# A change to a kernel

A Trainium2 kernel in Tile for eight cores. Each change is traced through the code before it is run; then its result is given, and at the end why.

## The inputs

From the reference program:

~~~python
kernel_name = 'mk_adj_resnorm_d2_adj_r2_e45fdf'
~~~

The reference program's inputs, by name, type and shape, before any split over the cores:

~~~text
x: bfloat16 [64, 128, 128]
adj: bfloat16 [64, 128, 128]
L0_gnn_widths: bfloat16 [20]
L0_gnn_offsets: bfloat16 [20]
L0_gnn_w_in2f: bfloat16 [128, 128]
L0_gnn_fw1: bfloat16 [20, 128]
L0_gnn_fb1: bfloat16 [128]
L0_gnn_fw2: bfloat16 [128, 128]
L0_gnn_fb2: bfloat16 [128]
L0_gnn_ow1: bfloat16 [128, 128]
L0_gnn_ob1: bfloat16 [128]
L0_gnn_ow2: bfloat16 [128, 128]
L0_gnn_ob2: bfloat16 [128]
L1_gnn_W: bfloat16 [128, 128]
L1_gnn_b: bfloat16 [128]
~~~

## The kernel

This version passes the check below. Parts that the changes do not touch are left out, as marked.

~~~python
import math
import concourse.bass as bass
import concourse.tile as tile
from concourse import mybir
from concourse.replica_groups import PhysicalAddress, get_dma_mask_from_physical, logical_to_physical_core_id
F32 = mybir.dt.float32
BF16 = mybir.dt.bfloat16
I16 = mybir.dt.int16
I32 = mybir.dt.int32
ACT = mybir.ActivationFunctionType
ALU = mybir.AluOpType
P = 128
B = 8
NS = 7
NO = 16
R = 20
LOG2 = math.log(2.0)
SQ = math.sqrt(math.pi) / 2
EPS = 1e-5
MAGIC = 1.5 * 2.0**23
CORES = [list(range(8))]
NC_ = 4
PE, AC, DV, PO = "pe", "act", "dve", "pool"
SLOTS = {"a": 1, "h": 2, "w": 2, "t": 4, "q": 1, "S": 3, "Z": 3}
HOP = {PE: 196, AC: 174, DV: 160, PO: 80}
class Plan:
    def __init__(self):
        self.ops, self.writers, self.tiles, self.rows, self.held = [], {}, {}, {}, {}
    def op(self, eng, cost, reads, writes, fn, tile=None, at=0, bias=0, row=None):
# ... lines 30 to 33 left out
        deps = [w for r in reads for w in self.writers.get(r, ())]
        deps += [w for r in writes for w in self.writers.get(r, ())]
        self.ops.append(dict(eng=eng, cost=cost, deps=sorted(set(deps)), fn=fn, at=at, tile=tile, bias=bias, prev=prev, keys=list(reads) + list(writes)))
# ... lines 37 to 40 left out
    def order(self):
        ops = self.ops
# ... lines 43 to 99 left out
def kernel(tc, ins, outs):
# ... lines 101 to 104 left out
    with tc.sbuf_pool(name="const", bufs=1) as cp, \
         tc.sbuf_pool(name="work", bufs=1) as wp, \
         tc.psum_pool(name="psum", bufs=1) as pp:
        def sb(name, shape, dt=BF16):
            return cp.tile(shape, dt, name=name)
# ... lines 110 to 112 left out
        prm = sb("prm", [R, P + 2])
        sp.dma_start(out=A[:, 0:4, :], in_=adj[:, 0:4, :])
        act.dma_start(out=A[:, 4:8, :], in_=adj[:, 4:8, :])
        sp.dma_start(out=prm[:, 0:P], in_=ins["L0_gnn_fw1"])
        sp.dma_start(out=prm[:, P:P + 1], in_=ins["L0_gnn_widths"].unsqueeze(1))
        sp.dma_start(out=prm[:, P + 1:P + 2], in_=ins["L0_gnn_offsets"].unsqueeze(1))
# ... lines 119 to 127 left out
        sp.dma_start(out=fb1[:], in_=ins["L0_gnn_fb1"].unsqueeze(1))
        sp.dma_start(out=fw2[:], in_=ins["L0_gnn_fw2"])
        sp.dma_start(out=rows[:, 0, :], in_=ins["L0_gnn_fb2"].unsqueeze(0))
        sp.dma_start(out=ow1[:], in_=ins["L0_gnn_ow1"])
        sp.dma_start(out=ob1[:], in_=ins["L0_gnn_ob1"].unsqueeze(1))
        sp.dma_start(out=ow2[:], in_=ins["L0_gnn_ow2"])
        sp.dma_start(out=rows[:, 1, :], in_=ins["L0_gnn_ob2"].unsqueeze(0))
        sp.dma_start(out=Wn[:], in_=ins["L1_gnn_W"])
        sp.dma_start(out=rows[:, 2, :], in_=ins["L1_gnn_b"].unsqueeze(0))
        ones = sb("ones", [P, P])
        avg = sb("avg", [P, P])
        ident = sb("ident", [P, P])
        halfpi = sb("halfpi", [P, 1], F32)
        zc = sb("zc", [P, 1], F32)
        epsc = sb("epsc", [P, 1], F32)
        mhalf = sb("mhalf", [P, 2], F32)
        nl = sb("nl", [P, 2, P])
# ... lines 145 to 151 stand in the diff
        KHI = K32[:].bitcast(BF16).rearrange("p (n t) -> p n t", t=2)
        c128 = sb("c128", [P, B, NS], I16)
        iotaS = sb("iotaS", [P, P, NS])
        tri = sb("tri", [P, P])
# ... lines 156 to 160 left out
        scl = sb("scl", [120, 1], F32)
        nbias = sb("nbias", [120, 1], F32)
        fw1_bd = sb("fw1_bd", [120, 6, P])
        AT = sb("AT", [P, B, P])
        ATf = AT[:].rearrange("p b i -> p (b i)")
# ... lines 166 to 169 left out
        dx = sb("dx", [P, 10, R, 6])
        sn = sb("sn", [P, 56], F32)
        YR = sb("YR", [P, B, 2, P])
        XT = sb("XT", [P, B, P])
        FT = sb("FT", [120, 10, P])
        fb1f = sb("fb1f", [P, 1], F32)
# ... lines 176 to 179 left out
        S0 = sb("S0", [P, 1])
        FB = sb("FB", [P, B, P])
        neg = sb("neg", [P, B, P])
        negc = sb("negc", [P, 1], F32)
# ... lines 184 to 194 stand in the diff
        OH = sb("OH", [P, B, P, NS])
        CW = sb("CW", [P, P])
        YC = sb("YC", [P, B, P])
        M = sb("M", [P, B, P])
# ... lines 199 to 209 left out
        ovc = sb("ovc", [P, 5], F32)
        ovb = sb("ovb", [P, 4])
        jrow = sb("jrow", [P, P], I16)
        OHJ = sb("OHJ", [P, B, P])
        ZO = sb("ZO", [P, P])
# ... lines 215 to 226 stand in the diff
        brow = sb("brow", [P, 2, P])
        rn = sb("rn", [P, B], F32)
        crow = sb("crow", [P, P])
        orow = sb("orow", [P, P])
        N = 2 * P
        EV = [sb(f"EV{c}", [P, 8, N]) for c in range(NC_)]
        AG = sb("AG", [P, NC_, N])
        ZW = sb("ZW", [P, P])
        ZT = sb("ZT", [P, P])
        T = {}
        pl = Plan()
        half = [pp.tile([P, 512], F32, name=f"half{k}") for k in range(2)]
        def ps(key, tag, shape=None, dt=F32):
# ... lines 240 to 245 left out
            T[key] = pp.tile(list(shape), dt, name=key.replace(".", "_"), tag=tag, bufs=SLOTS[tag])
            return T[key]
        def work(key, tag, shape, dt=BF16, bufs=4):
            T[key] = wp.tile(list(shape), dt, name=key.replace(".", "_"), tag=tag, bufs=SLOTS.get(tag, bufs))
# ... lines 250 to 252 left out
        def add(eng, cost, reads, writes, tile=None, at=0, bias=0, row=None):
            def deco(fn):
                pl.op(eng, cost, reads, writes, fn, tile, at, bias, row)
                return fn
            return deco
        def warm(t, n):
            for k in range(n):
                pe.matmul(t[:], lhsT=ones[:], rhs=ones[:].unsqueeze(1).to_broadcast([P, 4, P]), start=True, stop=True)
        for key, cost, fn in (
            ("ones", 141, lambda: dve.memset(ones[:], 1.0)),
            ("sel0", 385, lambda: dve.memset(sel6[:], 0.0)),
# ... lines 264 to 270 stand in the diff
            ("d80", 39, lambda: dve.memset(d8[:], 0.0)),
            ("FB", 335, lambda: dve.memset(FB[:], 0.0)),
            ("dr0", 39, lambda: dve.memset(dr[:], 0.0)),
        ):
            pl.op(DV, cost, [], [key], fn, bias=1e6 if key == "ones" else 0 if key in ("FB", "dr0") else 20000)
        for key, cost, fn in (
            ("ident", 238, lambda: pool.affine_select(out=ident[:], in_=ones[:], pattern=[[-1, P]], compare_op=ALU.is_equal,
# ... lines 278 to 286 left out
            ("tri", 238, lambda: pool.affine_select(out=tri[:], in_=ones[:], pattern=[[1, P]], compare_op=ALU.is_gt,
# ... lines 288 to 290 left out
            ("fb1f", 124, lambda: pool.tensor_copy(out=fb1f[:], in_=fb1[:])),
# ... lines 292 to 294 left out
        ):
            b = {"ident": 1e6, "K16": 9e5, "c128": 8e5, "iotaS": 7e5}.get(key, 0)
            pl.op(PO, cost, ["ones"], [key], fn, at={"fb1f": 6500, "ob1f": 9000}.get(key, 450), bias=b)
        @add(AC, 1283, [], ["sinld"], bias=1e6)
        def _():
            act.preload_act_table(ACT.Sin)
            act.dma_start(out=X[:], in_=ins["x"].rearrange("b i c -> i b c"))
        @add(DV, 131, ["ident"], ["selR"], bias=30000)
        def _():
            dve.tensor_copy(out=selR[:], in_=ident[0:R, 0:R].unsqueeze(2).to_broadcast([R, R, 6]))
        @add(DV, 131, ["ident", "sel0"], ["sel6"], bias=30000)
        def _():
            dve.tensor_copy(
                out=sel6[:].rearrange("p (a b) -> p a b", b=121)[:, :, 0:120].rearrange("p a (r u) -> p a r u", u=6)[:, :, :, 0],
                in_=ident[0:R, 0:R].unsqueeze(1).to_broadcast([R, 6, R]))
        ps("psw", "q")
        for h in range(2):
            @add(PE, 428 if h else 428 + 5 * 427, ["ident"] + (["psT"] if h else []), ["psT", f"psT{h}"], at=3600 if h else 650,
                 tile=("w", "psT") if h == 0 else None, bias=1e6)
            def _(h=h):
                if h == 0:
                    ps("psT", "w", (P, B, P), BF16)
                    warm(T["psw"], 5)
                for b in range(4 * h, 4 * h + 4):
                    pe.transpose(T["psT"][:, b, :], A[:, b, :], ident[:])
            @add(AC, 478, [f"psT{h}", "psT"], [f"AT{h}"], bias=1e6)
            def _(h=h):
                act.copy(out=AT[:, 4 * h:4 * h + 4, :], in_=T["psT"][:, 4 * h:4 * h + 4, :])
        for k in range(2):
            @add(PE, 330, ["sel6"], [f"psBD{k}"], at=4000, tile=("h", f"psBD{k}"))
            def _(k=k):
                t = ps(f"psBD{k}", "h")
                for u in range(3 * k, 3 * k + 3):
                    pe.matmul(t[0:120, (u % 3) * P:(u % 3 + 1) * P], lhsT=sel6[:, u * 120:(u + 1) * 120],
                              rhs=prm[:, 0:P], start=True, stop=True)
            @add(DV, 465, [f"psBD{k}"], [f"fw1{k}"])
            def _(k=k):
                dve.tensor_copy(out=fw1_bd[:, 3 * k:3 * k + 3, :].rearrange("p u g -> p (u g)"), in_=T[f"psBD{k}"][0:120, 0:3 * P])
        @add(PE, 350, ["AT0", "AT1", "selR", "ident"], ["psM"], at=5500, tile=("t", "psM"))
        def _():
            t = ps("psM", "t")
# ... lines 336 to 357 stand in the diff
                sl = slice(512 * h, 512 * h + 512)
                dve.scalar_tensor_tensor(out=KHI[:, sl, 1], in0=ATf[:, sl], scalar=5.0, in1=ATf[:, sl],
                                         op0=ALU.is_lt, op1=ALU.mult)
            @add(DV, 808, [f"K32{h}"], [f"K8{h}"])
            def _(h=h):
                for b in range(4 * h, 4 * h + 4):
                    dve.max(out=K8[:, b, :], in_=K32[:, b * P:(b + 1) * P])
        @add(DV, 98, ["K80", "K81", "d80"], ["d8"])
        def _():
            dve.tensor_scalar(out=d8[:, 0:56].rearrange("p (b s) -> p b s", s=NS), in0=K8h[:, :, 0:NS, 1], scalar1=0.0,
                              scalar2=None, op0=ALU.max)
        @add(DV, 381, ["d8"], ["dx"])
        def _():
            dve.tensor_copy(out=dx[:], in_=d8[:].rearrange("p (g u) -> p g u", u=6).unsqueeze(2).to_broadcast([P, 10, R, 6]))
        @add(AC, 1040, ["AT0", "AT1", "sinld", "halfpi"], ["SR"])
        def _():
            act.activation(YR[:, :, 1, :], AT[:], ACT.Sin, bias=halfpi[:], scale=-math.pi / 10)
        @add(AC, 233 + 1283, ["d8", "SR"], ["sn", "derf"], bias=1000)
        def _():
            act.activation(sn[:], d8[:, 0:56], ACT.Sin, bias=halfpi[:], scale=-math.pi / 10)
            act.preload_act_table(ACT.Derivative_Erf)
        for g, (g0, g1) in enumerate(((0, 4), (4, 8), (8, 10))):
            @add(PE, mm(128 * (g1 - g0)) + (427 * 3 if g == 0 else 0), ["dx", "ident"], [f"psD{g}"], tile=("h", f"psD{g}"))
            def _(g=g, g0=g0, g1=g1):
                t = ps(f"psD{g}", "h")
                if g == 0:
                    warm(t, 1)
                for q in range(g0, g1):
                    pe.matmul(t[0:120, (q - g0) * P:(q - g0 + 1) * P], lhsT=dx[:, q, :, :].rearrange("p r u -> p (r u)"),
                              rhs=ident[:], start=True, stop=True)
            @add(AC, 365 if g == 2 else 700, [f"psD{g}", "scl", "derf"], [f"FT{g}"] + ([] if g < 2 else []))
            def _(g=g, g0=g0, g1=g1):
                act.activation(FT[:, g0:g1, :].rearrange("p g n -> p (g n)"), T[f"psD{g}"][0:120, 0:(g1 - g0) * P],
                               ACT.Derivative_Erf, bias=nbias[:], scale=scl[:])
        @add(AC, 1283, ["FT0", "FT1", "FT2"], ["spld"])
        def _():
            act.preload_act_table(ACT.Softplus)
        @add(PE, 860, ["ident"], ["psX"], at=5500, tile=("w", "psX"))
        def _():
            t = ps("psX", "w", (P, B, P), BF16)
            for b in range(B):
                pe.transpose(t[:, b, :], X[:, b, :], ident[:])
        @add(AC, 904, ["psX"], ["XT"])
        def _():
            act.copy(out=XT[:], in_=T["psX"][:])
        for h in range(2):
            @add(PE, 428, ["XT"], [f"psY{h}"], at=6000, tile=("aw"[h], f"psY{h}"))
            def _(h=h):
                t = ps(f"psY{h}", "aw"[h])
                for b in range(4):
                    pe.matmul(t[:, b * P:(b + 1) * P], lhsT=XT[:, 4 * h + b, :], rhs=w_in[:], start=True, stop=True)
            @add(DV, 602, [f"psY{h}"], [f"Y{h}"])
            def _(h=h):
                dve.tensor_copy(out=YR[:, 4 * h:4 * h + 4, 0, :], in_=T[f"psY{h}"][:].rearrange("p (b f) -> p b f", f=P))
        @add(DV, 185, ["K80", "K81", "c128"], ["idx2"])
        def _():
            dve.tensor_tensor(out=idx2[:], in0=K8l[:, :, 0:NS, 0].unsqueeze(2).to_broadcast([P, B, 2, NS]),
                              in1=c128[:].unsqueeze(2).to_broadcast([P, B, 2, NS]), op=ALU.subtract)
# ... lines 416 to 424 left out
            def _(b=b):
                pool.tensor_tensor(out=YW[:, b, :, :], in0=YR[:, b, 0:1, :].to_broadcast([P, NS, P]),
                                   in1=w2[:, b, 0, :].unsqueeze(2).to_broadcast([P, NS, P]), op=ALU.mult)
# ... lines 428 to 433 left out
        for key, t, w, row, at in (("crow", crow, fw2, 0, 7500), ("orow", orow, ow2, 1, 9500)):
            @add(PE, 330, ["nl0", "nl1", "ones"], ["ps" + key], at=at, tile=("t", "ps" + key))
            def _(key=key, w=w, row=row):
                psC = ps("ps" + key, "t")
# ... lines 438 to 440 left out
            @add(AC, 158, ["ps" + key], [key + "h"])
            def _(key=key, t=t):
                act.copy(out=t[:], in_=T["ps" + key][:, 0:P])
            @add(DV, 202, [key + "h", "ps" + key], [key])
            def _(key=key, t=t):
                dve.tensor_tensor(out=t[64:128, :], in0=T["ps" + key][64:128, 0:P], in1=t[64:128, :], op=ALU.subtract)
        @add(PE, 60, ["fw10", "FT2"], ["psZ"], tile=("t", "psZ"))
        def _():
            pe.matmul(ps("psZ", "t")[:, 0:1], lhsT=fw1_bd[:, 2, :], rhs=FT[:, 9, 0:1], start=True, stop=True)
        @add(AC, 145, ["psZ", "spld", "fb1f"], ["S0"])
        def _():
            act.activation(S0[:], T["psZ"][:, 0:1], ACT.Softplus, bias=fb1f[:], scale=SQ)
        @add(PE, 115, ["S0", "crow", "avg"], ["psZ2"], tile=("t", "psZ2"))
        def _():
            t = ps("psZ2", "t")
            pe.matmul(t[:, 0:P], lhsT=avg[:], rhs=crow[:], start=True, stop=False)
            pe.matmul(t[:, 0:P], lhsT=S0[:, 0:1].to_broadcast([P, P]), rhs=fw2[:], start=False, stop=True)
        @add(AC, 158, ["psZ2"], ["CW"])
        def _():
            act.copy(out=CW[:], in_=T["psZ2"][:, 0:P])
        @add(DV, 602, ["CW", "Y0", "Y1"], ["YC"])
        def _():
            dve.tensor_tensor(out=YC[:], in0=YR[:, :, 0, :], in1=CW[:].unsqueeze(1).to_broadcast([P, B, P]), op=ALU.mult)
        @add(DV, 335, ["AT0", "AT1"], ["M"])
        def _():
            dve.tensor_scalar(out=M[:], in0=AT[:], scalar1=0.0, scalar2=None, op0=ALU.is_equal)
        span = [(u // 2, (0, 4) if u % 2 == 0 else (4, NS)) for u in range(2 * B)]
        for u, (b, (s0, s1)) in enumerate(span):
# ... lines 469 to 471 left out
            @add(PE, mm(n * P), ["fw10", "fw11"] + [f"FT{min(q // 24, 2)}" for q in qs], [f"pH{u}"], tile=("h", f"pH{u}"), row="pH")
            def _(u=u, qs=qs):
                t = ps(f"pH{u}", "h")
                for k, q in enumerate(qs):
                    pe.matmul(t[:, k * P:(k + 1) * P], lhsT=fw1_bd[:, q % 6, :], rhs=FT[:, q // 6, :], start=True, stop=True)
            @add(AC, 145 + 106 * n, [f"pH{u}", "fb1f", "spld"], [f"S{u}"], tile=("S", f"S{u}"), row="S")
            def _(u=u, n=n):
                t = work(f"S{u}", "S", [P, 512])
                act.activation(t[:, 0:n * P], T[f"pH{u}"][:, 0:n * P], ACT.Softplus, bias=fb1f[:], scale=SQ)
            @add(PE, mm(2 * n * P), [f"S{u}", "crow", "avg"], [f"pW{u}"], tile=("w", f"pW{u}"), row="pW")
            def _(u=u, n=n):
                t = ps(f"pW{u}", "w")
                pe.matmul(t[:, 0:n * P], lhsT=avg[:], rhs=crow[:].unsqueeze(1).to_broadcast([P, n, P]), start=True, stop=False)
                for s in range(n):
                    pe.matmul(t[:, s * P:(s + 1) * P], lhsT=T[f"S{u}"][:, s * P:(s + 1) * P], rhs=fw2[:], start=False,
                              stop=(s == n - 1))
            @add(DV, 69 + 134 * n, [f"pW{u}", f"YW{b}"], [f"Z{u}"], tile=("Z", f"Z{u}"), row="Z")
            def _(u=u, b=b, n=n, s0=s0, s1=s1):
                t = work(f"Z{u}", "Z", [P, 4, P])
                dve.tensor_tensor(out=t[:, 0:n, :], in0=T[f"pW{u}"][:, 0:n * P].rearrange("p (s f) -> p s f", f=P),
                                  in1=YW[:, b, s0:s1, :], op=ALU.mult)
            @add(PE, mm(n * P) + (115 if u % 4 == 3 else 0), [f"Z{u}", f"OH{b}"] + (["YC", "M"] if u % 4 == 3 else []), [f"psA{c}"],
                 tile=("a", f"psA{c}") if u % 4 == 0 else None, row="psA")
            def _(u=u, b=b, c=c, k=k, n=n, s0=s0):
                if u % 4 == 0:
                    ps(f"psA{c}", "a")
                t = T[f"psA{c}"]
                for s in range(n):
                    pe.matmul(t[:, k * P:(k + 1) * P], lhsT=T[f"Z{u}"][:, s, :], rhs=OH[:, b, :, s0 + s],
                              start=(u % 4 == 0 and s == 0), stop=False)
                if u % 4 == 3:
                    for kk in range(2):
# ... lines 504 to 510 stand in the diff
            @add(DV, 263, [f"K8{b // 4}"], ["KO"])
            def _(b=b):
                dve.scalar_tensor_tensor(out=KO[:, b, :], in0=K32[:, b * P:(b + 1) * P], scalar=K8[:, b, 7:8],
                                         in1=K32[:, b * P:(b + 1) * P], op0=ALU.is_lt, op1=ALU.mult)
        for d in range(len(pl.ops) - B, len(pl.ops)):
            pl.ops[d]["deps"] = [x for x in pl.ops[d]["deps"] if x < len(pl.ops) - B]
        @add(DV, 77, ["K80", "K81"], ["O8a"])
        def _():
            dve.max(out=O8[:, 0:8], in_=K8[:, :, 7])
        @add(DV, 1135, ["KO"], ["O8b"])
        def _():
            dve.max(out=O8[:, 8:16], in_=KO[:].rearrange("p b i -> p (b i)"))
        for k, o8 in enumerate(("O8a", "O8b")):
            @add(DV, 77, [o8], [f"ov{k}"])
            def _(k=k):
                dve.tensor_scalar(out=ov[:, 8 * k:8 * k + 8], in0=OHI[:, 8 * k:8 * k + 8, 1], scalar1=0.0, scalar2=0.0,
                                  op0=ALU.is_gt, op1=ALU.add, accum_out=cnt[:, k:k + 1])
        @add(DV, 70, ["ov0", "ov1"], ["cntb"])
        def _():
            dve.tensor_copy(out=cntb[:], in_=cnt[:])
        @add(DV, 77, ["ov0", "ov1"], ["big0"])
        def _():
            dve.tensor_scalar(out=big[:].rearrange("p k s -> p (k s)"), in0=ov[:], scalar1=-1000.0, scalar2=1000.0,
                              op0=ALU.mult, op1=ALU.add)
# ... lines 535 to 546 stand in the diff
        @add(PE, 60, ["cntb", "ffb", "ones"], ["psFl"], tile=("t", "psFl"))
        def _():
            t = ps("psFl", "t")
            for k, v in enumerate((cntb[:, 0:1], cntb[:, 1:2], ffb[:])):
                pe.matmul(t[:, 0:1], lhsT=ones[:], rhs=v, start=(k == 0), stop=(k == 2))
        @add(DV, 77, ["psFl"], ["nf"])
        def _():
            dve.tensor_scalar(out=nf[:], in0=T["psFl"][:, 0:1], scalar1=P + 0.5, scalar2=None, op0=ALU.is_lt)
        @add(DV, 77, ["psFl"], ["flag"])
        def _():
            dve.tensor_scalar(out=flag[:], in0=T["psFl"][:, 0:1], scalar1=P + 0.5, scalar2=None, op0=ALU.is_gt)
        def dense():
# ... lines 559 to 600 stand in the diff
            pe.matmul(psS[:, 0:1], lhsT=tri[:], rhs=cntb[:, 0:1], start=True, stop=False)
            pe.matmul(psS[:, 0:1], lhsT=tri[:], rhs=cntb[:, 1:2], start=False, stop=False)
            pe.matmul(psS[:, 1:2], lhsT=tri[:], rhs=cntb[:, 0:1], start=False, stop=False)
            pe.matmul(psS[:, 1:2], lhsT=tri[:], rhs=cntb[:, 1:2], start=False, stop=False)
            pe.matmul(psS[:, 1:2], lhsT=ident[:], rhs=cntb[:, 0:1], start=False, stop=True)
        @add(DV, 85, ["psS", "big"], ["posb"])
        def _():
            dve.tensor_tensor(out=posb[:].rearrange("p (k s) -> p k s", s=8),
                              in0=T["psS"][:, 0:2].unsqueeze(2).to_broadcast([P, 2, 8]), in1=big[:], op=ALU.add)
        @add(DV, 1135, ["posb", "iotaO"], ["PS"])
        def _():
            dve.tensor_tensor(out=PS[:], in0=iotaO[:], in1=posb[:].unsqueeze(1).to_broadcast([P, P, NO]), op=ALU.is_equal)
        @add(DV, 77, ["O8a", "O8b"], ["cb"])
        def _():
            dve.tensor_single_scalar(out=cb[:], in_=O16[:, :, 0], scalar=896, op=ALU.bitwise_and)
        @add(DV, 77, ["O8a", "O8b"], ["vals0"])
        def _():
            dve.tensor_copy(out=vals[:, :, 0], in_=OHI[:, :, 1])
        @add(DV, 77, ["cb"], ["vals2"])
        def _():
            dve.tensor_copy(out=vals[:, :, 2], in_=cb[:])
        @add(DV, 85, ["cb"], ["vals1"])
        def _():
            dve.tensor_tensor(out=vals[:, :, 1], in0=O16[:, :, 0], in1=cb[:], op=ALU.subtract)
        @add(PE, 920, ["PS", "vals0", "vals1", "vals2", "vals3"], ["psV"], tile=("t", "psV"))
        def _():
            t = ps("psV", "t")
            for s in range(NO):
                pe.matmul(t[:, 0:4], lhsT=PS[:, :, s], rhs=vals[:, s, :], start=(s == 0), stop=(s == NO - 1))
        @add(DV, 69, ["psV"], ["ovc"])
        def _():
            dve.tensor_copy(out=ovc[:, 0:4], in_=T["psV"][:, 0:4])
# ... lines 633 to 651 stand in the diff
            pe.matmul(t[:, 0:P], lhsT=ovb[:, 2:3].to_broadcast([P, P]), rhs=ident[:], start=True, stop=False)
            pe.matmul(t[:, 0:P], lhsT=ovb[:, 3:4].to_broadcast([P, P]), rhs=ident[:], start=False, stop=True)
        @add(DV, 198, ["psJ"], ["jrow"])
        def _():
            dve.tensor_copy(out=jrow[:], in_=T["psJ"][:, 0:P])
        @add(DV, 602, ["jrow", "jcolx"], ["OHJ"])
        def _():
            dve.tensor_tensor(out=OHJ[:], in0=jcolx[:], in1=jrow[:].unsqueeze(1).to_broadcast([P, B, P]), op=ALU.is_equal)
        @add(PE, 900, ["OHJ", "Y0", "Y1", "SR"], ["psG"], tile=("t", "psG"))
        def _():
            t = ps("psG", "t")
            for b in range(B):
                pe.matmul(t[:, 0:2 * P], lhsT=OHJ[:, b, :], rhs=YR[:, b, :, :].rearrange("p t f -> p (t f)"),
                          start=(b == 0), stop=(b == B - 1))
        @add(AC, 158, ["psG"], ["YG"])
        def _():
            act.copy(out=YG[:], in_=T["psG"][:, 0:P])
        @add(DV, 263, ["psG", "iota", "ovc"], ["wov0"])
        def _():
            dve.scalar_tensor_tensor(out=sg[:], in0=iota[:, 0:P], scalar=ovc[:, 1:2], in1=T["psG"][:, P:2 * P],
                                     op0=ALU.is_equal, op1=ALU.mult, accum_out=wov[:])
        @add(DV, 70, ["wov0"], ["wov"])
        def _():
            dve.tensor_tensor(out=wov[:], in0=wov[:], in1=wov[:], op=ALU.mult)
# ... lines 676 to 693 stand in the diff
            pe.matmul(t[:, 0:P], lhsT=avg[:], rhs=crow[:], start=True, stop=False)
            pe.matmul(t[:, 0:P], lhsT=So[:], rhs=fw2[:], start=False, stop=True)
        @add(DV, 202, ["pWo", "YG"], ["ZO"])
        def _():
            dve.tensor_tensor(out=ZO[:], in0=T["pWo"][:, 0:P], in1=YG[:], op=ALU.mult)
        @add(PE, 60, ["ZO"], ["psZT"], tile=("t", "psZT"))
        def _():
            pe.transpose(ps("psZT", "t", (P, P), BF16), ZO[:], ident[:])
        @add(AC, 158, ["psZT"], ["ZT"])
        def _():
            act.copy(out=ZT[:], in_=T["psZT"])
        @add(PE, 60, ["ZT"], ["psZW"], at=9500, tile=("t", "psZW"))
        def _():
            pe.matmul(ps("psZW", "t")[:, 0:P], lhsT=ZT[:], rhs=ow1[:], start=True, stop=True)
        @add(AC, 158, ["psZW", "nf"], ["ZW"])
        def _():
            act.activation(ZW[:], T["psZW"][:, 0:P], ACT.Copy, scale=nf[:])
        @add(PO, 1849, ["rn", "ident"], ["DG"])
        def _():
            pool.tensor_tensor(out=DG[:], in0=ident[:].unsqueeze(1).to_broadcast([P, B, P]),
                               in1=rn[:].unsqueeze(2).to_broadcast([P, B, P]), op=ALU.mult)
        for h in range(4):
            @add(PE, mm(256), ["DG"], [f"psN{h}"], tile=("t", f"psN{h}"))
            def _(h=h):
                t = ps(f"psN{h}", "t")
                for b in range(2):
                    pe.matmul(t[:, b * P:(b + 1) * P], lhsT=A[:, 2 * h + b, :], rhs=DG[:, 2 * h + b, :], start=True, stop=True)
            @add(AC, 264, [f"psN{h}"], [f"AN{h}"])
            def _(h=h):
                act.copy(out=AN[:, 2 * h:2 * h + 2, :].rearrange("p b f -> p (b f)"), in_=T[f"psN{h}"])
        @add(PE, 120, ["ident", "ones"], ["psWT"], at=11000, tile=("t", "psWT"))
        def _():
            pe.transpose(ps("psWT", "t", (P, P), BF16), Wn[:], ident[:])
        @add(AC, 316, ["psWT"], ["WT2"])
        def _():
            act.copy(out=WT2[:, 0, :], in_=T["psWT"])
            act.activation(WT2[:, 1, :], T["psWT"], ACT.Copy, scale=0.01)
        @add(PE, 60, ["ones"], ["psB"], at=11000, tile=("t", "psB"))
        def _():
            pe.matmul(ps("psB", "t")[:, 0:P], lhsT=ones[0:1, :], rhs=rows[:, 2, :], start=True, stop=True)
        @add(AC, 316, ["psB"], ["brow"])
        def _():
            act.activation(brow[:, 0, :], T["psB"][:, 0:P], ACT.Copy, scale=0.5)
            act.activation(brow[:, 1, :], T["psB"][:, 0:P], ACT.Copy, scale=0.005)
# ... lines 738 to 758 left out
                def _():
                    rs = work(key + ".rs", "rs", [P, 2], F32)
                    act.activation(rs[:], T[key + ".mv"][:, :, 1], ACT.Sqrt, bias=epsc[:], scale=1.0)
# ... lines 762 to 781 left out
        for c in range(NC_):
# ... lines 783 to 791 left out
            def _(c=c):
                t = work(f"S2.{c}", "S2", [P, N])
                act.activation(t[:], T[f"ps2.{c}"][:, 0:N], ACT.Softplus, bias=ob1f[:], scale=1.0)
# ... lines 795 to 807 left out
            @add(PE, mm(N), [f"X1.{c}", f"AN{c}"], [f"psG1.{c}"], tile=(tg, f"psG1.{c}"))
            def _(c=c, lo=lo, tg=tg):
                t = ps(f"psG1.{c}", tg)
                for b in range(2):
                    pe.matmul(t[:, b * P:(b + 1) * P], lhsT=T[f"X1.{c}"][:, b, :], rhs=AN[:, lo + b, :], start=True, stop=True)
            @add(AC, 264, [f"psG1.{c}"], [f"G1.{c}"])
            def _(c=c):
                act.copy(out=work(f"G1.{c}", "G1", [P, N])[:], in_=T[f"psG1.{c}"][:, 0:N])
            @add(PE, 3 * mm(N), [f"G1.{c}", "WT2", "brow", "avg"], [f"psO.{c}", f"psOd.{c}"], tile=(tg, f"psO.{c}"))
            def _(c=c, tg=tg):
                t = ps(f"psO.{c}", tg)
                pe.matmul(t[:, 0:N], lhsT=avg[:], rhs=brow[:, 0:1, :].to_broadcast([P, 2, P]), start=True, stop=False)
# ... lines 820 to 823 left out
            @add(AC, 264, [f"psO.{c}"], [f"U.{c}"])
            def _(c=c):
                act.activation(work(f"U.{c}", "U", [P, N])[:], T[f"psO.{c}"][:, 0:N], ACT.Relu, scale=0.99)
            @add(PE, 5 * mm(N), [f"G1.{c}", f"X1.{c}", "WT2", "brow", "avg", f"psOd.{c}"], [f"psQ.{c}"], tile=("qhwa"[c], f"psQ.{c}"))
            def _(c=c, tw=tw):
                t = ps(f"psQ.{c}", "qhwa"[c])
                pe.matmul(t[:, 0:N], lhsT=avg[:], rhs=brow[:, 1:2, :].to_broadcast([P, 2, P]), start=True, stop=False)
                for b in range(2):
                    for q in range(2):
                        pe.matmul(t[64 * b:64 * b + 64, q * P:(q + 1) * P], lhsT=ident[:, q:P:2], rhs=T[f"X1.{c}"][:, b, :],
# ... lines 834 to 838 left out
            @add(PE, mm(N), [f"U.{c}", "ident"], [f"psQ.{c}"])
            def _(c=c):
                pe.matmul(T[f"psQ.{c}"][:, 0:N], lhsT=ident[:], rhs=T[f"U.{c}"][:], start=False, stop=True)
            def src2(c=c):
                return [T[f"psQ.{c}"][:, q * P:(q + 1) * P] for q in range(2)]
            def dst2(c=c):
                return EV[c][:, 0, :].rearrange("p (t f) -> p t f", f=P)
            norm(f"psQ.{c}", src2, dst2, False)
            apply(f"psQ.{c}", f"OUT.{c}", src2, dst2, c)
# ... lines 848 to 853 stand in the diff
        def send(c):
            for arm in tc.SwitchCoreId([EN.Pool, EN.SP]):
                rank = arm.logical % 8
                node = dict(node_id=arm.node_id_4)
# ... lines 858 to 863 left out
                else:
                    cc.wait_entry_barrier(synchronizes=[EV[c][:, 1:8, :]])
                    cc.wait_inc(cc.sems[c], sum(m.bit_count() for m in masks[1:]), acquire=[EV[c][:, 1:8, :]])
# ... lines 867 to 876 stand in the diff
~~~

## The check

Each version is built for the chip and then run in the instruction-level simulator with its race detector on. The run must end, and the outputs must be finite and agree with the reference within bounds. A version can fail by a data race, a semaphore race, a deadlock, NaN or inf, wrong values, a read of memory that it has not written, or a refusal by the build. The simulator fills memory that was never written with NaN and refuses most reads of bytes that still belong to an earlier tile. Tile gives a tile its slot at its first write; tiles of one tag take their slots in the order in which the code first writes them, while other ready work may be reordered; a deadlock over slots is found when the kernel is built. The race detector takes semaphore waits and drains, with what follows from them, as order. Queue order serves between TensorE's matmuls and transposes, except in the row-tile case below; on another engine it does not order a compute instruction's write after an earlier compute instruction's read, whatever the distance. It also counts as data races, when nothing orders them, two engines on one PSUM bank and 32-partition quadrant, reads included; two matmuls from different row tiles of one tiling mode into one bank and quadrant; and two Pool instructions in which different Q7 cores both read or both write the same 16 partitions, the cores being counted from each operand's start partition. A wait on an engine's compute instruction covers its earlier compute instructions. Most reads of SBUF or PSUM bytes last written under another tensor's name are refused, padding included.

## Change 1, to the kernel above

~~~diff
--- before.py
+++ after.py
@@ -145,7 +145,6 @@
         sel6 = sb("sel6", [R, 6 * 121])
         selR = sb("selR", [R, R, 6])
         d8 = sb("d8", [P, 60])
-        einv = sb("einv", [P, R], F32)
         hi = float(-0.69140625)
         K32 = sb("K32", [P, B * P], F32)
         K16 = K32[:].bitcast(I16).rearrange("p (n t) -> p n t", t=2)
@@ -184,11 +183,12 @@
         ffb = sb("ffb", [P, 1])
         nf = sb("nf", [P, 1], F32)
         flag = sb("flag", [P, 1], I32)
-        dr = sb("dr", [P, 66])
-        dxr = sb("dxr", [P, 11, R, 6])
-        FTr = sb("FTr", [120, 11, P])
-        wr = sb("wr", [P, 64], F32)
-        kr = sb("kr", [P, 64], F32)
+        dr = sb("dr", [P, 6])
+        dxr = sb("dxr", [P, R, 6])
+        yr = sb("yr", [P, P])
+        FTr = sb("FTr", [120, P])
+        wr = sb("wr", [P, 4], F32)
+        kr = sb("kr", [P, 4], F32)
         Sr = sb("Sr", [P, 512])
         Zr = sb("Zr", [P, 4, P])
         YW = sb("YW", [P, B, NS, P])
@@ -215,12 +215,9 @@
         OHI2 = sb("OHI2", [P, B * P])
         wov = sb("wov", [P, 1], F32)
         sg = sb("sg", [P, P])
-        dxo = sb("dxo", [P, R], F32)
-        FOT = sb("FOT", [P, R])
-        FO = sb("FO", [R, P])
+        FO = sb("FO", [120, P])
         So = sb("So", [P, P])
         YG = sb("YG", [P, P])
-        ro = sb("ro", [P, 2, R], F32)
         AN = sb("AN", [P, B, P])
         DG = sb("DG", [P, B, P])
         WT2 = sb("WT2", [P, 2, P])
@@ -264,7 +261,6 @@
             ("halfpi", 8, lambda: dve.memset(halfpi[:], math.pi / 2)),
             ("epsc", 8, lambda: dve.memset(epsc[:], EPS)),
             ("mhalf", 9, lambda: dve.memset(mhalf[:], -0.5)),
-            ("einv", 28, lambda: dve.memset(einv[:], math.exp(-1.0))),
             ("nl0", 141, lambda: dve.memset(nl[:, 0, :], hi)),
             ("nl1", 141, lambda: dve.memset(nl[:, 1, :], -LOG2 - hi)),
             ("avg", 141, lambda: dve.memset(avg[:], 1.0 / 64)),
@@ -336,22 +332,16 @@
             for b in range(B):
                 pe.matmul(t[:, b:b + 1], lhsT=AT[:, b, :], rhs=ones[:, 0:1], start=True, stop=True)
             pe.matmul(t[0:120, 8:10], lhsT=selR[:].rearrange("p r u -> p (r u)"), rhs=prm[:, P:P + 2], start=True, stop=True)
-            for k in range(2):
-                pe.matmul(t[:, 10 + k * R:10 + (k + 1) * R], lhsT=prm[:, P + k:P + k + 1].to_broadcast([R, P]),
-                          rhs=ident[0:R, 0:R], start=True, stop=True)
         @add(DV, 460, ["psM"], ["scl"])
         def _():
             t = T["psM"]
             dve.reciprocal(scl[:], t[0:120, 8:9])
             dve.tensor_scalar(out=scl[:], in0=scl[:], scalar1=math.sqrt(0.5), scalar2=None, op0=ALU.mult)
             dve.scalar_tensor_tensor(out=nbias[:], in0=t[0:120, 9:10], scalar=-1.0, in1=scl[:], op0=ALU.mult, op1=ALU.mult)
-        @add(DV, 500, ["psM"], ["ro", "rn"])
+        @add(DV, 80, ["psM"], ["rn"])
         def _():
             t = T["psM"]
-            dve.reciprocal(ro[:, 0, :], t[:, 10:10 + R])
             dve.reciprocal(rn[:], t[:, 0:B])
-            dve.tensor_copy(out=ro[:, 1, :], in_=t[:, 10 + R:10 + 2 * R])
-            dve.tensor_scalar(out=ro[:, 0, :], in0=ro[:, 0, :], scalar1=math.sqrt(0.5), scalar2=None, op0=ALU.mult)
         for h in range(2):
             @add(DV, 602, [f"AT{h}", "K16"], [f"K32{h}"])
             def _(h=h):
@@ -504,7 +494,7 @@
                         pe.matmul(t[:, kk * P:(kk + 1) * P], lhsT=YC[:, 2 * c + kk, :], rhs=M[:, 2 * c + kk, :], start=False,
                                   stop=(kk == 1))
             if u % 4 == 3:
-                @add(AC, 264, [f"psA{c}", "nf"], [f"AG{c}"])
+                @add(AC, 264, [f"psA{c}"], [f"AG{c}"])
                 def _(c=c):
                     act.activation(AG[:, c, :], T[f"psA{c}"][:, 0:N], ACT.Copy, scale=nf[:])
         for b in range(B):
@@ -535,12 +525,17 @@
         @add(DV, 85, ["big0", "iota8"], ["big"])
         def _():
             dve.tensor_tensor(out=big[:], in0=big[:], in1=iota8[:], op=ALU.add)
-        @add(DV, 335, ["AT0", "AT1"], ["negc"])
-        def _():
-            dve.tensor_scalar(out=neg[:], in0=AT[:], scalar1=0.0, scalar2=0.0, op0=ALU.is_lt, op1=ALU.add, accum_out=negc[:])
-        @add(DV, 77, ["negc"], ["negm"])
-        def _():
-            dve.tensor_scalar(out=negc[:], in0=negc[:], scalar1=0.5, scalar2=1024.0, op0=ALU.is_gt, op1=ALU.mult)
+        @add(PO, 4090, ["AT0", "AT1"], ["negc"], bias=8000)
+        def _():
+            pool.tensor_scalar(out=neg[:], in0=AT[:], scalar1=0.0, scalar2=0.0, op0=ALU.is_lt, op1=ALU.add)
+        @add(PE, 400, ["negc", "ones"], ["psNg"], tile=("t", "psNg"))
+        def _():
+            t = ps("psNg", "t")
+            for b in range(B):
+                pe.matmul(t[:, 0:1], lhsT=neg[:, b, :], rhs=ones[:, 0:1], start=(b == 0), stop=(b == B - 1))
+        @add(DV, 77, ["psNg"], ["negm"])
+        def _():
+            dve.tensor_scalar(out=negc[:], in0=T["psNg"][:, 0:1], scalar1=0.5, scalar2=1024.0, op0=ALU.is_gt, op1=ALU.mult)
         @add(DV, 77, ["negm", "ov1"], ["ffb"])
         def _():
             dve.scalar_tensor_tensor(out=ffb[:], in0=ov[:, 15:16], scalar=1024.0, in1=negc[:], op0=ALU.mult, op1=ALU.add)
@@ -559,42 +554,36 @@
             q = T["psw"]
             rv = nc.values_load(flag[0:1, 0:1], min_val=0, max_val=1)
             with tc.If(rv != 0):
-                with tc.For_i(0, 16, 1) as r:
-                    dve.tensor_copy(out=dr[:, 0:64].rearrange("p (b s) -> p b s", s=8), in_=AT[:, :, bass.ds(r * 8, 8)])
-                    dve.tensor_copy(out=dxr[:], in_=dr[:].rearrange("p (g u) -> p g u", u=6).unsqueeze(2).to_broadcast([P, 11, R, 6]))
-                    dve.tensor_scalar(out=kr[:], in0=dr[:, 0:64], scalar1=0.1, scalar2=MAGIC, op0=ALU.mult, op1=ALU.add)
-                    dve.tensor_scalar(out=kr[:], in0=kr[:], scalar1=MAGIC, scalar2=None, op0=ALU.subtract)
-                    dve.scalar_tensor_tensor(out=wr[:], in0=kr[:], scalar=-10.0, in1=dr[:, 0:64], op0=ALU.mult, op1=ALU.add)
-                    dve.tensor_scalar(out=wr[:], in0=wr[:], scalar1=-5.0, scalar2=5.0, op0=ALU.max, op1=ALU.min)
-                    dve.tensor_scalar(out=kr[:], in0=wr[:], scalar1=-1.0, scalar2=None, op0=ALU.mult)
-                    dve.tensor_tensor(out=wr[:], in0=wr[:], in1=kr[:], op=ALU.max)
-                    act.preload_act_table(ACT.Sin)
-                    act.activation(wr[:], wr[:], ACT.Sin, bias=halfpi[:], scale=-math.pi / 10)
-                    dve.scalar_tensor_tensor(out=kr[:], in0=dr[:, 0:64], scalar=5.0, in1=wr[:], op0=ALU.is_lt, op1=ALU.mult)
-                    dve.tensor_tensor(out=wr[:], in0=kr[:], in1=wr[:], op=ALU.mult)
-                    act.preload_act_table(ACT.Derivative_Erf)
-                    for g in range(0, 11, 4):
-                        n = min(4, 11 - g)
-                        for k in range(n):
-                            pe.matmul(q[0:120, k * P:(k + 1) * P], lhsT=dxr[:, g + k, :, :].rearrange("p r u -> p (r u)"),
-                                      rhs=ident[:], start=True, stop=True)
-                        act.activation(FTr[:, g:g + n, :].rearrange("p g n -> p (g n)"), q[0:120, 0:n * P], ACT.Derivative_Erf,
-                                       bias=nbias[:], scale=scl[:])
-                    act.preload_act_table(ACT.Softplus)
-                    for g in range(16):
+                with tc.For_i(0, B, 1) as b:
+                    with tc.For_i(0, P, 4) as i:
+                        dve.tensor_copy(out=dr[:, 0:4].unsqueeze(1), in_=AT[:, bass.ds(b, 1), bass.ds(i, 4)])
+                        dve.tensor_copy(out=yr[:].unsqueeze(1), in_=YR[:, bass.ds(b, 1), 0, :])
+                        dve.tensor_copy(out=dxr[:], in_=dr[:].unsqueeze(1).to_broadcast([P, R, 6]))
+                        dve.tensor_scalar(out=kr[:], in0=dr[:, 0:4], scalar1=0.1, scalar2=MAGIC, op0=ALU.mult, op1=ALU.add)
+                        dve.tensor_scalar(out=kr[:], in0=kr[:], scalar1=MAGIC, scalar2=None, op0=ALU.subtract)
+                        dve.scalar_tensor_tensor(out=wr[:], in0=kr[:], scalar=-10.0, in1=dr[:, 0:4], op0=ALU.mult, op1=ALU.add)
+                        dve.tensor_scalar(out=wr[:], in0=wr[:], scalar1=-5.0, scalar2=5.0, op0=ALU.max, op1=ALU.min)
+                        dve.scalar_tensor_tensor(out=wr[:], in0=wr[:], scalar=-1.0, in1=wr[:], op0=ALU.mult, op1=ALU.max)
+                        act.preload_act_table(ACT.Sin)
+                        act.activation(wr[:], wr[:], ACT.Sin, bias=halfpi[:], scale=-math.pi / 10)
+                        dve.scalar_tensor_tensor(out=kr[:], in0=dr[:, 0:4], scalar=5.0, in1=wr[:], op0=ALU.is_lt, op1=ALU.mult)
+                        dve.tensor_tensor(out=wr[:], in0=kr[:], in1=wr[:], op=ALU.mult)
+                        act.preload_act_table(ACT.Derivative_Erf)
+                        pe.matmul(q[0:120, 0:P], lhsT=dxr[:].rearrange("p r u -> p (r u)"), rhs=ident[:], start=True, stop=True)
+                        act.activation(FTr[:], q[0:120, 0:P], ACT.Derivative_Erf, bias=nbias[:], scale=scl[:])
+                        act.preload_act_table(ACT.Softplus)
                         for k in range(4):
-                            pe.matmul(q[:, k * P:(k + 1) * P], lhsT=fw1_bd[:, (4 * g + k) % 6, :], rhs=FTr[:, (4 * g + k) // 6, :],
-                                      start=True, stop=True)
+                            pe.matmul(q[:, k * P:(k + 1) * P], lhsT=fw1_bd[:, k, :], rhs=FTr[:], start=True, stop=True)
                         act.activation(Sr[:], q[:], ACT.Softplus, bias=fb1f[:], scale=SQ)
                         pe.matmul(q[:], lhsT=avg[:], rhs=crow[:].unsqueeze(1).to_broadcast([P, 4, P]), start=True, stop=False)
                         for k in range(4):
                             pe.matmul(q[:, k * P:(k + 1) * P], lhsT=Sr[:, k * P:(k + 1) * P], rhs=fw2[:], start=False, stop=(k == 3))
                         for k in range(4):
-                            dve.scalar_tensor_tensor(out=Zr[:, k, :], in0=q[:, k * P:(k + 1) * P], scalar=wr[:, 4 * g + k:4 * g + k + 1],
-                                                     in1=YR[:, g // 2, 0, :], op0=ALU.mult, op1=ALU.mult)
+                            dve.scalar_tensor_tensor(out=Zr[:, k, :], in0=q[:, k * P:(k + 1) * P], scalar=wr[:, k:k + 1],
+                                                     in1=yr[:], op0=ALU.mult, op1=ALU.mult)
                         for k in range(4):
                             pe.matmul(q[:, k:k + 1], lhsT=Zr[:, k, :], rhs=ones[:, 0:1], start=True, stop=True)
-                        dve.tensor_copy(out=FB[:, g // 2, bass.ds(r * 8 + 4 * (g % 2), 4)], in_=q[:, 0:4])
+                        dve.tensor_copy(out=FB[:, bass.ds(b, 1), bass.ds(i, 4)], in_=q[:, 0:4].unsqueeze(1))
         @add(PE, 130, ["cntb", "tri", "ident"], ["psS"], tile=("t", "psS"))
         def _():
             psS = ps("psS", "t")
@@ -633,19 +622,9 @@
         @add(DV, 69, ["psV"], ["ovb"])
         def _():
             dve.tensor_copy(out=ovb[:], in_=T["psV"][:, 0:4])
-        @add(DV, 150, ["ovc", "ro"], ["dxo0"])
-        def _():
-            dve.scalar_tensor_tensor(out=dxo[:], in0=ro[:, 1, :], scalar=ovc[:, 0:1], in1=ro[:, 0, :], op0=ALU.subtract,
-                                     op1=ALU.mult)
-        @add(DV, 90, ["dxo0"], ["dxo"])
-        def _():
-            dve.tensor_tensor(out=dxo[:], in0=dxo[:], in1=dxo[:], op=ALU.mult)
         @add(DV, 70, ["ovc"], ["ovc4"])
         def _():
             dve.tensor_tensor(out=ovc[:, 4:5], in0=ovc[:, 1:2], in1=ovc[:, 2:3], op=ALU.add)
-        @add(PO, 3529, ["dxo", "einv"], ["FOT"])
-        def _():
-            pool.tensor_tensor(out=FOT[:], in0=einv[:], in1=dxo[:], op=ALU.pow)
         @add(PE, 115, ["ovb", "ident"], ["psJ"], tile=("t", "psJ"))
         def _():
             t = ps("psJ", "t")
@@ -676,18 +655,20 @@
         @add(DV, 456, ["wov", "ovc4"], ["OHI2"])
         def _():
             dve.tensor_scalar(out=OHI2[:], in0=iota[:], scalar1=ovc[:, 4:5], scalar2=wov[:], op0=ALU.is_equal, op1=ALU.mult)
-        @add(PE, 60, ["FOT", "ident"], ["psF"], tile=("t", "psF"))
-        def _():
-            pe.transpose(ps("psF", "t", (P, P), BF16)[0:R, :], FOT[:], ident[:])
-        @add(DV, 131, ["psF"], ["FO"])
-        def _():
-            dve.tensor_copy(out=FO[:], in_=T["psF"][0:R, :])
+        @add(PE, 60, ["ovb", "ident"], ["psF"], tile=("t", "psF"))
+        def _():
+            pe.matmul(ps("psF", "t")[0:120, 0:P], lhsT=ovb[:, 0:1].to_broadcast([P, 120]), rhs=ident[:], start=True, stop=True)
+        @add(AC, 2 * 1283 + 264, ["psF", "spld", "scl"], ["FO"])
+        def _():
+            act.preload_act_table(ACT.Derivative_Erf)
+            act.activation(FO[:], T["psF"][0:120, 0:P], ACT.Derivative_Erf, bias=nbias[:], scale=scl[:])
+            act.preload_act_table(ACT.Softplus)
         @add(PE, 60, ["FO"], ["pHo"], tile=("t", "pHo"))
         def _():
-            pe.matmul(ps("pHo", "t")[:, 0:P], lhsT=prm[:, 0:P], rhs=FO[:], start=True, stop=True)
-        @add(AC, 251, ["pHo", "spld"], ["So"])
-        def _():
-            act.activation(So[:], T["pHo"][:, 0:P], ACT.Softplus, bias=fb1f[:], scale=1.0)
+            pe.matmul(ps("pHo", "t")[:, 0:P], lhsT=fw1_bd[:, 0, :], rhs=FO[:], start=True, stop=True)
+        @add(AC, 251, ["pHo", "spld", "fb1f"], ["So"])
+        def _():
+            act.activation(So[:], T["pHo"][:, 0:P], ACT.Softplus, bias=fb1f[:], scale=SQ)
         @add(PE, 115, ["So", "crow"], ["pWo"], tile=("t", "pWo"))
         def _():
             t = ps("pWo", "t")
@@ -848,6 +829,8 @@
             @add(PO, 100, [f"OUT.{c}"], [f"EV.{c}"], row="EV")
             def _(c=c):
                 send(c)
+        gate = next(o for o in pl.ops if "Z2" in o["keys"])
+        gate["deps"] += [n for k in ("flag", "nf", "FB", "dr0") for n in pl.writers[k]]
         EN = mybir.EngineType
         ov_ = out.rearrange("(r c b) (h t) f -> c (b h) r (t f)", c=NC_, b=2, t=2)
         cc = None
@@ -867,10 +850,8 @@
                     sp.dma_start(out=ov_[c], in_=EV[c][:])
         with tc.manual_schedule(engines={EN.PE, EN.Activation, EN.DVE, EN.Pool}):
             with tc.collective(replica_groups=CORES, shared_outs=[e[:] for e in EV], sems=NC_) as cc:
-                checked = False
                 for _, o in pl.order():
-                    if not checked and any(k.startswith("ps2.") for k in o["keys"]):
-                        checked = True
+                    if "Z2" in o["keys"]:
                         dense()
                     T["slot"] = o.get("slot")
                     o["fn"]()
~~~

### Trace

1. The hunks in order.
- `einv` loses its tile and its memset.
- `dr` shrinks to [P,6], `dxr` to [P,R,6], `FTr` to [120,P], `wr` and `kr` to [P,4]. `yr` [P,P] is new.
- `dxo`, `FOT` and `ro` go. `FO` becomes [120,P].
- `psM` loses columns 10 to 49, and the `rn` op keeps one reciprocal.
- `AG{c}` drops the key `nf`.
- The negative test moves to Pool (`neg`), PE (`psNg`, tag t) and DVE (`negc`).
- `dense` becomes two nested `For_i` loops on bank `q`.
- The outlier filter goes through `psF`, `FO`, `pHo` and `So`, with Derivative_Erf on ACT.
- A gate gives the Z2 op extra deps, and `dense()` is called wherever `"Z2" in o["keys"]`.

2. Removed names. Among the printed lines, `einv`, `dxo`, `FOT` and `ro` were used only in removed ops. `psM` columns 0:8 and 0:120 by 8:10 are still written and are exactly what `rn`, `scl` and `nbias` read. Each matmul there has `start=True, stop=True`, so clearing the bank's bits destroys no partial sum. SBUF shrinks overall: `FTr` and `dxr` lose far more than `yr` adds.

3. The negative test. `pool.tensor_scalar(out=neg[:], in0=AT[:], ...)` has SBUF operands only, so the Trainium skill's ban on GpSimd in PSUM is not met. Both operands start at partition 0, so each Q7 core keeps to its own 16 partitions. `psNg[m,0]` sums `neg[k,b,m]` over k and the eight b, with start at b=0 and stop at b=7. The counts are integers in fp32. `negc` is then 0 or 1024 per column m. Before, it was per partition k; the later `ones` matmul in `psFl` sums over partitions, so any negative still pushes the total above 128.5. `negc` is written in full by the DVE op before `ffb` reads it. The key `negc` now stands for `neg`, and `psNg` lists it.

4. The dense loop, first trip b=0, i=0. `dr[:, 0:4].unsqueeze(1)` is [P,1,4], matching `AT[:, ds(0,1), ds(0,4)]`. Columns 4 and 5 of `dr` are read through `dxr`; `dr0` memsets all six columns, and the gate lists it. `dxr` as [P,120] against `ident` fills `q[0:120,0:128]`, exactly what `FTr` reads. `fw1_bd[:, k, :]` for k=0..3 selects unit u=k of the row order r*6+u. The four matmuls fill all 512 columns before `Sr` reads `q[:]`. The next group starts once over 512 columns and adds four slices. `Zr` reads q, then columns 0:4 are rewritten and copied into `FB[:, ds(0,1), ds(0,4)]`. A middle trip (b=3, i=64) and the last (b=7, i=124, columns 124 to 127) stay in range. `yr` is loaded on each trip before use. The scale `SQ` pairs with Derivative_Erf, as on the `S{u}` path. The engines hand over within one TileContext, whose dependency tracking supplies the waits.

5. How many times is `dense()` called? `keys=list(reads) + list(writes)`. The DVE op for u=2 has keys `pW2`, `YW1`, `Z2`; the PE op for u=2 reads `Z2` and has it too. `psZ2` is a different string, and list membership is exact. So `dense()` is emitted twice, where `checked` formerly allowed once. Does the second copy do harm? It reads `AT`, `YR`, `crow` and `flag`, which nothing printed rewrites between the two, and it stores the same values into `FB`; it does not add to it. `psA0` is open as an accumulation group in tag `a`, while `dense` uses `psw` in tag `q`, another tile, and two live PSUM tiles do not share a bank. The next `q` user is `psQ.0`, which follows AG0 through G1 and so comes after both copies. The repeat costs time, not correctness.

6. The gate. `gate` is the first op holding `Z2`, the DVE product. It gets the writers of `flag`, `nf`, `FB` and `dr0`. `flag` and `nf` have larger indices than the gate, so these are forward edges. Is there a cycle? `flag` comes from `psFl`, from `cntb` and `ffb`, from `ov0`, `ov1` and `negm`, from O8, K8, KO and `psNg`; none needs Z2. `psFl` and `psNg` need slots of tag t. The other printed t tiles of the outlier path have readers that wait on DVE or ACT work, and `psZW` waits on `nf`; none waits on Z2, so slots come free. `pW2` and `pW3` may both sit in `w` meanwhile, which the flag chain does not use. The body of `order` is left out; the printed lines show an acyclic graph.

7. `AG{c}` without `nf`. AG0 follows `psA0`, whose u=2 part reads Z2, which follows `nf`. Later c follow through row `Z` if rows keep order; the row code is left out. For c=1 and up the Z ops come after Z2 under that reading. The old key was added before any op wrote `nf`, so by the printed `deps` line it bound nothing; the gate is stricter.

8. What else does `dense` read at its earlier place? S2 brings `fb1f` and `spld`; pH2 brings `fw10` and `fw11`; pW2 brings `crow`; `spld` brings the FT ops and, through them, `scl`. `YR[:, ds(b,1), 0, :]` also needs Y1, which is not an edge of the gate: YW1 needs only the first half. Y1 is one 602 ns copy on DVE, while the flag chain holds the long KO, O8b and Pool steps. An order with Y1 after Z2 is conceivable but unlikely, and matters only if the branch is taken.

9. The ACT tables. `dense` ends each trip on Softplus and stands after `spld`. `FO` loads Derivative_Erf, runs and reloads Softplus inside one function, and lists `spld`, so no Softplus op falls between in ACT's order. The Sin users precede `derf`, since `sn` lists `SR`.

10. The outlier path. `psF[0:120,n]` is `ovb[n,0]`, with all 120 rows and 128 columns written. The value is a one-hot pick of the bf16 half of OHI, so reading `ovb` instead of `ovc` loses nothing if `vals` is bf16; its declaration is left out. `FO` row r*6+u holds filter r, and `fw1_bd[:, 0, :]` keeps u=0, giving the former product times 2/sqrt(pi), undone by `SQ`. `pHo` lists only `FO`, not `fw10`. Is `fw1_bd` written by then? `psBD0` may go at 4000, and pH0 needs its copy early, while `FO` waits for O8, `PS` and `psV`. The margin is large, though no printed edge enforces it.

11. Weighing. No certain fault was found. The double emission only repeats the same stores. The riskiest new access is the early read of `YR` and `FB` in `dense`: `gate["deps"] += ...` closes `FB`, and schedule distance covers Y1. The remaining doubt lies with the unlisted `fw10` and `Y1` edges and the unseen `order`. A pass is forecast.

Verdict before the run: it passes the check (chance of passing: 73 in 100).

### Result

The version passed the check.

## Why change 1 passed

A near version read memory that it had not written, or went out of bounds:

~~~text
concourse.bass_interp.WorkerFailure: Worker process crashed during simulation: 1 (exit code 1), 2 (exit code 1), 3 (exit code 1), 4 (exit code 1), 5 (exit code 1), 6 (exit code 1), 7 (exit code 1), 8 (exit code 1)
Worker 1 raised RuntimeError: Attempt to read data for sbuf tensor flag_170 (id: 57) accessed memory that's uninitialized
(The other workers' errors are in this exception's `raised`, and on stderr.)
~~~

From that version to this one:

~~~diff
--- before.py
+++ after.py
@@ -476,5 +476,5 @@
                     pe.matmul(t[:, s * P:(s + 1) * P], lhsT=T[f"S{u}"][:, s * P:(s + 1) * P], rhs=fw2[:], start=False,
                               stop=(s == n - 1))
-            @add(DV, 69 + 134 * n, [f"pW{u}", f"YW{b}"] + (["flag", "nf", "FB", "dr0"] if u == 2 else []), [f"Z{u}"], tile=("Z", f"Z{u}"), row="Z")
+            @add(DV, 69 + 134 * n, [f"pW{u}", f"YW{b}"], [f"Z{u}"], tile=("Z", f"Z{u}"), row="Z")
             def _(u=u, b=b, n=n, s0=s0, s1=s1):
                 t = work(f"Z{u}", "Z", [P, 4, P])
@@ -495,5 +495,5 @@
                                   stop=(kk == 1))
             if u % 4 == 3:
-                @add(AC, 264, [f"psA{c}", "nf"], [f"AG{c}"])
+                @add(AC, 264, [f"psA{c}"], [f"AG{c}"])
                 def _(c=c):
                     act.activation(AG[:, c, :], T[f"psA{c}"][:, 0:N], ACT.Copy, scale=nf[:])
@@ -830,4 +830,6 @@
             def _(c=c):
                 send(c)
+        gate = next(o for o in pl.ops if "Z2" in o["keys"])
+        gate["deps"] += [n for k in ("flag", "nf", "FB", "dr0") for n in pl.writers[k]]
         EN = mybir.EngineType
         ov_ = out.rearrange("(r c b) (h t) f -> c (b h) r (t f)", c=NC_, b=2, t=2)
~~~

The riskiest point is the moved `dense()`, whose `nc.values_load(flag[0:1, 0:1], ...)` reads `flag`. It is now emitted before each op whose keys hold `Z2`, so the first of them must be placed after the DVE op that writes `flag`.

The deciding rule is in the code. `pl.op` forms deps at declaration through `self.writers.get(r, ())`, so a name whose writer is declared later contributes no edge.

The near version put `"flag", "nf", "FB", "dr0"` among the reads of the `u == 2` op. `FB` and `dr0` had already been declared, but `flag` and `nf` come later in the text, so those two names bound nothing. Its run stopped with `flag_170` read while "uninitialized", which fits `dense()` being emitted before the `flag` op. The message names the tensor but not the reading instruction; the `values_load` is the likely one.

This version adds `gate["deps"] += [n for k in (...) for n in pl.writers[k]]` after those ops are declared, so the edges are real. `next(...)` picks the first declared op with `Z2`, the DVE product; the PE op that reads `Z2` follows it. Dropping `nf` from `AG{c}` removed another name that had bound nothing. The kernel before the change emitted `dense()` only at the first `ps2.` op.

On a chip. No chip run of this version is shown, and a pass in the simulator leaves that open.

The trace in hindsight. The forecast was right. Step 6 decided it: the gate gets the writers of `flag` and `nf`, and those are forward edges. Step 7 saw that an early key "bound nothing", which is the near version's fault, but applied it to `nf` alone. Step 11 then named `YR` and `FB` as riskiest, although `flag` was the read the gate had to protect.

Step 11 is false in one detail: it counts `FB` among the early reads in `dense`, but `dense` only writes `FB`, as step 5 had said. Steps 6 and 7 rest on the left-out `order` and row code. Step 8's "YW1 needs only the first half" rests on the left-out key list of the `YW{b}` op. Step 10 rests on the unseen `vals`.

The pass shows that the build found no slot deadlock and that the double emission is tolerated by the build and by this run, which does not show whether the branch was entered. Whether `Y1` precedes an entered branch, and whether `fw10` always precedes `pHo`, is settled for this schedule at most.

To carry over. When a consumer is moved earlier in a planner that resolves names at declaration, check that each name it lists already has a writer there; a later writer needs its edge added after both ops are declared.
